# Softmax denominator matmul, projection bank rotation and engine instruction order in the attention phase

A Trainium2 kernel in raw Bass, reviewed for correctness before it was run.

## The reference

~~~python
import numpy as np
import jax
import jax.numpy as jnp
def _softmax(x, axis=-1):
    return jax.nn.softmax(x, axis=axis)
def _gelu(x):
    return jax.nn.gelu(x, approximate=True)
def _silu(x):
    return jax.nn.silu(x)
def _sigmoid(x):
    return jax.nn.sigmoid(x)
def _layernorm(x, axis=-1, eps=1e-05):
    m = jnp.mean(x, axis=axis, keepdims=True)
    v = jnp.var(x, axis=axis, keepdims=True)
    return (x - m) / jnp.sqrt(v + eps)
def _scatter_add(tgt, idx, src, axis=0):
    return tgt.at[idx].add(src)
def _segment_sum(src, seg, n):
    return jax.ops.segment_sum(src, seg, n)
kernel_name = 'mk_seq_preln_d1_jaxref_r4_123956'
def setup_inputs(seed: int=0):
    np.random.seed(seed)
    _w = jnp.asarray
    def _L0_attn_setup():
        import jax, jax.numpy as jnp
        import numpy as np
        B, S, D, H = (4, 1024, 256, 16)
        DH = D // H
        key = jax.random.key(seed)
        ks = jax.random.split(key, 6)
        std = 0.02
        return {'hidden_states': jax.random.normal(ks[0], (B, S, D), jnp.float32), 'Wq': jax.random.normal(ks[1], (D, D), jnp.float32) * std, 'bq': jnp.zeros((D,), jnp.float32), 'Wqa': jax.random.normal(ks[2], (D, H), jnp.float32) * std, 'bqa': jnp.zeros((H,), jnp.float32), 'Wk': jax.random.normal(ks[3], (D, D), jnp.float32) * std, 'bk': jnp.zeros((D,), jnp.float32), 'Wka': jax.random.normal(ks[4], (D, H), jnp.float32) * std, 'bka': jnp.zeros((H,), jnp.float32), 'Wt': jax.random.normal(ks[5], (D, D), jnp.float32) * std, 'bt': jnp.zeros((D,), jnp.float32)}
    _L0_attn_in = _L0_attn_setup()
    def _L0_ffn_setup():
        import jax, jax.numpy as jnp
        import numpy as np
        D, H, O, E, TOPK = (256, 1024, 256, 8, 2)
        B, S = (4, 256)
        key = jax.random.key(seed)
        ks = jax.random.split(key, 12)
        std = 0.02
        return {'hidden_states': jax.random.normal(ks[0], (B, S, D), dtype=jnp.float32), 'norm_weight': jnp.ones((D,), dtype=jnp.float32), 'router_w': jax.random.normal(ks[1], (E, D), dtype=jnp.float32) * std, 'sw1': jax.random.normal(ks[2], (D, H), dtype=jnp.float32) * (1.0 / np.sqrt(D)), 'sb1': jnp.zeros((H,), dtype=jnp.float32), 'sw2': jax.random.normal(ks[3], (H, O), dtype=jnp.float32) * (1.0 / np.sqrt(H)), 'sb2': jnp.zeros((O,), dtype=jnp.float32), 'ew1': jax.random.normal(ks[4], (E, D, H), dtype=jnp.float32) * (1.0 / np.sqrt(D)), 'eb1': jnp.zeros((E, H), dtype=jnp.float32), 'ew2': jax.random.normal(ks[5], (E, H, O), dtype=jnp.float32) * (1.0 / np.sqrt(H)), 'eb2': jnp.zeros((E, O), dtype=jnp.float32)}
    _L0_ffn_in = _L0_ffn_setup()
    _d = {'L0_attn_hidden_states': _L0_attn_in['hidden_states'], 'L0_attn_Wq': _L0_attn_in['Wq'], 'L0_attn_bq': _L0_attn_in['bq'], 'L0_attn_Wqa': _L0_attn_in['Wqa'], 'L0_attn_bqa': _L0_attn_in['bqa'], 'L0_attn_Wk': _L0_attn_in['Wk'], 'L0_attn_bk': _L0_attn_in['bk'], 'L0_attn_Wka': _L0_attn_in['Wka'], 'L0_attn_bka': _L0_attn_in['bka'], 'L0_attn_Wt': _L0_attn_in['Wt'], 'L0_attn_bt': _L0_attn_in['bt'], 'L0_ffn_norm_weight': _L0_ffn_in['norm_weight'], 'L0_ffn_router_w': _L0_ffn_in['router_w'], 'L0_ffn_sw1': _L0_ffn_in['sw1'], 'L0_ffn_sb1': _L0_ffn_in['sb1'], 'L0_ffn_sw2': _L0_ffn_in['sw2'], 'L0_ffn_sb2': _L0_ffn_in['sb2'], 'L0_ffn_ew1': _L0_ffn_in['ew1'], 'L0_ffn_eb1': _L0_ffn_in['eb1'], 'L0_ffn_ew2': _L0_ffn_in['ew2'], 'L0_ffn_eb2': _L0_ffn_in['eb2']}
    _x0 = _d['L0_attn_hidden_states']
    _d['L0_attn_hidden_states'] = jax.random.normal(jax.random.fold_in(jax.random.key(seed), 1), (2, 2048, 256), dtype=_x0.dtype)
    del _x0
    return _d
def reference(L0_attn_hidden_states, L0_attn_Wq, L0_attn_bq, L0_attn_Wqa, L0_attn_bqa, L0_attn_Wk, L0_attn_bk, L0_attn_Wka, L0_attn_bka, L0_attn_Wt, L0_attn_bt, L0_ffn_norm_weight, L0_ffn_router_w, L0_ffn_sw1, L0_ffn_sb1, L0_ffn_sw2, L0_ffn_sb2, L0_ffn_ew1, L0_ffn_eb1, L0_ffn_ew2, L0_ffn_eb2):
    def _L0_attn_ref(hidden_states, Wq, bq, Wqa, bqa, Wk, bk, Wka, bka, Wt, bt):
        import jax, jax.numpy as jnp
        import numpy as np
        B, S, D, H = (4, 1024, 256, 16)
        DH = D // H
        b, s, dm = hidden_states.shape
        h = bqa.shape[0]
        dh = dm // h
        scale = 1.0 / np.sqrt(dh)
        mixed_q = hidden_states @ Wq + bq
        mixed_k = hidden_states @ Wk + bk
        q_score = (mixed_q @ Wqa + bqa) * scale
        q_w = jax.nn.softmax(q_score, axis=1)
        pooled_q = jnp.einsum('bsh,bshd->bhd', q_w, mixed_q.reshape(b, s, h, dh))
        pooled_q = pooled_q.reshape(b, 1, dm)
        mixed_qk = mixed_k * pooled_q
        k_score = (mixed_qk @ Wka + bka) * scale
        k_w = jax.nn.softmax(k_score, axis=1)
        pooled_k = jnp.einsum('bsh,bshd->bhd', k_w, mixed_qk.reshape(b, s, h, dh))
        wv = pooled_k[:, None, :, :] * mixed_q.reshape(b, s, h, dh)
        wv = wv.reshape(b, s, dm)
        return wv @ Wt + bt + mixed_q
    def _L0_ffn_ref(hidden_states, norm_weight, router_w, sw1, sb1, sw2, sb2, ew1, eb1, ew2, eb2):
        import jax, jax.numpy as jnp
        import numpy as np
        D, H, O, E, TOPK = (256, 1024, 256, 8, 2)
        B, S = (4, 256)
        b, s, d = hidden_states.shape
        var = jnp.mean(jnp.square(hidden_states), axis=-1, keepdims=True)
        normed = hidden_states * jax.lax.rsqrt(var + 1e-08) * norm_weight
        shared = jnp.maximum(normed @ sw1 + sb1, 0.0) @ sw2 + sb2
        flat = normed.reshape(-1, d)
        T = flat.shape[0]
        probs = jax.nn.sigmoid(flat @ router_w.T)
        scores, idx = jax.lax.top_k(probs, TOPK)
        w = scores / (jnp.sum(scores, axis=-1, keepdims=True) + 1e-06)
        comb = jnp.zeros((T, E), dtype=flat.dtype)
        comb = comb.at[jnp.arange(T)[:, None], idx].add(w)
        h = jnp.maximum(jnp.einsum('td,edh->teh', flat, ew1) + eb1[None, :, :], 0.0)
        eo = jnp.einsum('teh,eho->teo', h, ew2) + eb2[None, :, :]
        routed = jnp.einsum('teo,te->to', eo, comb)
        return shared + routed.reshape(b, s, -1)
    x = L0_attn_hidden_states
    x = x + _L0_attn_ref(_layernorm(x, axis=-1), L0_attn_Wq, L0_attn_bq, L0_attn_Wqa, L0_attn_bqa, L0_attn_Wk, L0_attn_bk, L0_attn_Wka, L0_attn_bka, L0_attn_Wt, L0_attn_bt)
    x = x + _L0_ffn_ref(_layernorm(x, axis=-1), L0_ffn_norm_weight, L0_ffn_router_w, L0_ffn_sw1, L0_ffn_sb1, L0_ffn_sw2, L0_ffn_sb2, L0_ffn_ew1, L0_ffn_eb1, L0_ffn_ew2, L0_ffn_eb2)
    return x
_drawn_inputs = setup_inputs
def setup_inputs(seed=0):
    import zlib
    import numpy as np
    out = dict(_drawn_inputs(seed))
    spreads = {'L0_attn_bq': (0.0, 0.1),
     'L0_attn_bqa': (0.0, 2.0),
     'L0_attn_bk': (0.0, 0.624),
     'L0_attn_bka': (0.0, 2.0),
     'L0_attn_bt': (0.0, 0.1),
     'L0_ffn_norm_weight': (1.0, 0.2),
     'L0_ffn_sb1': (0.0, 0.1),
     'L0_ffn_sb2': (0.0, 0.1),
     'L0_ffn_eb1': (0.0, 0.1),
     'L0_ffn_eb2': (0.0, 0.1)}
    factors = {'L0_attn_Wqa': 47.661, 'L0_attn_Wk': 25.165, 'L0_attn_Wka': 33.281, 'L0_attn_Wt': 5.296}
    for name, (base, spread) in spreads.items():
        noise = np.random.default_rng([zlib.crc32(name.encode()), seed]).standard_normal(out[name].shape)
        drawn = base * np.exp(spread * noise) if base else spread * noise
        out[name] = jnp.asarray(drawn.astype(out[name].dtype))
    for name, factor in factors.items():
        out[name] = (out[name] * factor).astype(out[name].dtype)
    return out
~~~

## The kernel before

This version passed the check below.

Parts that the change does not touch are left out, as marked.

~~~python
from contextlib import ExitStack
import numpy as np
import concourse.bass as bass
from concourse import mybir
ALU = mybir.AluOpType
ACT = mybir.ActivationFunctionType
F32 = mybir.dt.float32
F32R = mybir.dt.float32r
BF16 = mybir.dt.bfloat16
I32 = mybir.dt.int32
U32 = mybir.dt.uint32
X = mybir.AxisListType.X
P = 128
D, KD = 256, 2
H, MH = 1024, 8
E = 8
NH = 16
B, S = 2, 2048
T = B * S
NT = T // P
CH = 4
NC = NT // CH
GRP = [(0, 8), (8, 16), (16, 24), (24, 32)]
ZGRP = [(0, 8), (8, 16), (16, 24), (24, 32)]
ROWS = {"S": 4, "A": 4, "B": 2, "C": 1}
PATTERN = "BACABBACABACABBACABACACABAC"
NA, NBT, NCT = (PATTERN.count(k) for k in "ABC")
SLOTS = NA + NBT + NCT
UNITS = 4 * NA + 2 * NBT + NCT
ROW_B, ROW_C, ROW_END = 4 * NA * P, (4 * NA + 2 * NBT) * P, UNITS * P
SH = NT // 4
SA = 5
SZ = SH - SA
FIND = 2
CW = 72
NP = 2 * NT
PAIRS = 8
MAXU = T // P
W2 = KD * H
EPS_LN, EPS_RMS, EPS_W = 1e-5, 1e-8, 1e-6
SCALE = float(D // NH) ** -0.5
C_ID, C_TRI, C_ONE = 0, P, 2 * P
C_EYE = 3 * P
C_HM = C_EYE + KD * D
C_IOTA = C_HM + KD * NH
C_SCAN = C_IOTA + NT * E
C_THR = C_SCAN + E * NT
C_RHO = C_THR + E * MAXU
C_CUM = C_RHO + SLOTS * E
C_LANE = C_CUM + 3 * E
C_TILE = C_LANE + P
C_ROW = C_TILE + NP
C_HILO = C_ROW + 1
C_ALL = C_HILO + 1
A_WQT = 0
A_WQA = KD * D
A_WKA = A_WQA + KD * 32
A_BQ = A_WKA + KD * 32
A_BK = A_BQ + KD
A_RW = A_BK + KD
A_BQA = A_RW + KD * 32
A_BKA = A_BQA + 1
A_WQ = A_BKA + 1
A_WK, A_WT, A_WKT = A_WQ + KD * D, A_WQ + 2 * KD * D, A_WQ + 3 * KD * D
A_ALL = A_WKT + KD * D
def build(nc, x, consts, attn, norm, bt, wpack, b1pack, b2pack, out):
    with ExitStack() as ctx:
        def sb(name, shape, dt=F32):
            return ctx.enter_context(nc.sbuf_tensor(name, shape, dt))
        def ps(name, shape):
            return ctx.enter_context(nc.psum_tensor(name, shape, F32))
        def sem(name):
            return ctx.enter_context(nc.semaphore(name))
        zs = nc.dram_tensor("token_in", [T, D], F32).ap()
        ys = nc.dram_tensor("token_out", [2 * T, D], F32).ap()
        x_sb = sb("x_sb", [P, NT, D])
        with ExitStack() as experts:
            w3 = experts.enter_context(nc.sbuf_tensor("w3", [P, 2, W2], F32R))
        with ExitStack() as projection:
            xlow = projection.enter_context(nc.sbuf_tensor("xlow", [P, SH, KD, 512], F32R))
# ... lines 81 to 109 left out
        with ExitStack() as routing:
            routing.enter_context(nc.sbuf_tensor("two_slots", [P, 2, 2, W2], F32))
            unit_hot = [routing.enter_context(nc.sbuf_tensor(f"unit_hot{i}", [P, PAIRS, CW], BF16)) for i in range(2)]
            value_hot = [routing.enter_context(nc.sbuf_tensor(f"value_hot{i}", [P, PAIRS, 2, CW], BF16)) for i in range(2)]
            ones_hot = routing.enter_context(nc.sbuf_tensor("ones_hot", [P, NT * E], BF16))
            tri_hot = routing.enter_context(nc.sbuf_tensor("tri_hot", [P, 2, P], BF16))
# ... lines 116 to 121 left out
        with ExitStack() as routing:
            lane_hot = routing.enter_context(nc.sbuf_tensor("lane_hot", [P, 2, PAIRS, P], BF16))
        xin = sb("xin", [P, 2, 4, D])
        with ExitStack() as projection:
            projection.enter_context(nc.sbuf_tensor("mixes", [P, B, KD, D], F32))
            mhl = projection.enter_context(nc.sbuf_tensor("mhl", [P, 2, KD, D], F32R))
# ... lines 128 to 141 left out
        with ExitStack() as early:
            z_sb = early.enter_context(nc.sbuf_tensor("z_sb", [P, NT, D], F32))
            att = early.enter_context(nc.sbuf_tensor("att", [P, A_ALL], F32))
            cpair = early.enter_context(nc.sbuf_tensor("cpair", [P, B, D], F32R))
            one2 = early.enter_context(nc.sbuf_tensor("one2", [P, P], F32R))
            stats = early.enter_context(nc.sbuf_tensor("stats", [P, NT, 6], F32))
            ssum, sdif, sm2, mean, var, vare, rstd, nmr = (
                early.enter_context(nc.sbuf_tensor(name, [P, NT], F32))
                for name in ("ssum", "sdif", "sm2", "mean", "var", "vare", "rstd", "nmr"))
            gk = early.enter_context(nc.sbuf_tensor("gk", [P, KD, B, 32], F32))
            pool_sb = early.enter_context(nc.sbuf_tensor("pool_sb", [P, B, KD, NH], F32))
# ... lines 153 to 156 left out
        RING = 4
# ... lines 158 to 184 left out
        lgT = flat[:, 0:1024].rearrange("p (r n) -> p r n", r=2)
        x_rows = x.rearrange("b (p t) d -> b p t d", p=P)
        out_rows = out.rearrange("b (p t) d -> b p t d", p=P)
        def tiles_of(rows, a, z):
            b = a * B // NT
            return rows[b][:, a - b * NT // B:z - b * NT // B, :]
        zs_rows = zs.rearrange("(n p) d -> p n d", p=P)
        ys_rows = ys.rearrange("(k n p) d -> k p n d", k=2, p=P)
        lanes = cst[:, C_LANE:C_LANE + P].rearrange("p (o j) -> p o j", o=1)
        tiles = cst[:, C_TILE:C_TILE + NP].rearrange("p (n o) -> p n o", o=1)
        C_POOL, C_HEAD = 0, D
        C_FOLD, C_SB, C_SUM, C_MAX = 0, 2 * P, 2 * P, 3 * P
        def wide(ap, n):
            return ap.rearrange("p (o n) -> p o n", o=1).to_broadcast([ap.shape[0], P // n, n])
        first_loaded = [sem(f"first_loaded{n}") for n in range(CH)]
        x_loaded = [sem(f"x_loaded{c}") for c in range(NC)]
        cst_loaded, table_loaded, att_loaded, fold_loaded = sem("cst_loaded"), sem("table_loaded"), sem("att_loaded"), sem("fold_loaded")
        nw_loaded, bt_loaded, rw_ready = sem("nw_loaded"), sem("bt_loaded"), sem("rw_ready")
        raw_loaded = [sem("raw_loaded0"), sem("raw_loaded1")]
        b1_loaded, b2_loaded = [sem("b1_loaded0"), sem("b1_loaded1")], [sem("b2_loaded0"), sem("b2_loaded1")]
# ... lines 205 to 220 left out
        fold_ps, aq_ready = sem("fold_ps"), sem("aq_ready")
        def by_batch(name):
            return [sem(f"{name}{b}") for b in range(B)]
        score_ps, rowmax_ready, rowmaxT_ps = by_batch("score_ps"), by_batch("rowmax_ready"), by_batch("rowmaxT_ps")
        headmax_ready, max_ps, bias_ready = by_batch("headmax_ready"), by_batch("max_ps"), by_batch("bias_ready")
        prob_ready, probT_ps, probT_ready = by_batch("prob_ready"), by_batch("probT_ps"), by_batch("probT_ready")
        pooled_ps, rsum_ready, pooled_div = by_batch("pooled_ps"), by_batch("rsum_ready"), by_batch("pooled_div")
        pooledT_ps, pooled_sb, headed_ps = by_batch("pooledT_ps"), by_batch("pooled_sb"), by_batch("headed_ps")
        gk_ready, key_ps, key_ready = by_batch("gk_ready"), by_batch("key_ps"), by_batch("key_ready")
        mix_ready, m_ps, m_ready, crow_ready = by_batch("mix_ready"), by_batch("m_ps"), by_batch("m_ready"), by_batch("crow_ready")
        proj_ps, x1_ready = sem("proj_ps"), sem("x1_ready")
        xhigh_ready, xlow_ready = sem("xhigh_ready"), sem("xlow_ready")
        m_low, crow_ps = by_batch("m_low"), by_batch("crow_ps")
        var2_ready, zscale_ready = sem("var2_ready"), sem("zscale_ready")
        z_even, z_odd, zT_ps, zT_ready = sem("z_even"), sem("z_odd"), sem("zT_ps"), sem("zT_ready")
# ... lines 236 to 245 left out
        NG = len(kinds)
# ... lines 247 to 252 left out
        use = [min(max(g - SA + 1, 0), SLOTS + 1) for g in range(NG)]
        nth = [kinds[:g].count(kinds[g]) for g in range(NG)]
        late_w1 = [g > 0 and kinds[g - 1] + kinds[g] == "CA" for g in range(NG)]
        slot_of = [nth[g] + {"A": 0, "B": NA, "C": NA + NBT}[kinds[g]] for g in range(SA, SA + SLOTS)]
        unit_of = [{"A": 4 * nth[g], "B": 4 * NA + 2 * nth[g], "C": 4 * NA + 2 * NBT + nth[g]}[kinds[g]]
                   for g in range(SA, SA + SLOTS)]
        high_by_dve = [j < 4 if g == 0 else kinds[g] in "BC" or (g >= SA + SLOTS and j % 4 == 3) for g in range(NG) for j in range(2 * nrow[g])]
        casts = [sum(high_by_dve[:i + 1]) for i in range(L0[NG - 1] + 2 * nrow[-1])]
        QX = Q0[SA + SLOTS] - Q0[SA]
        rows_of_side = [sum(nrow[SA + i] for i in range(j + 1) if i % 2 == j % 2) for j in range(SLOTS)]
        by_dve = [t for a, z in GRP for t in range(a, z) if t % 2 == 0 or (z <= 16 and t == z - 1)]
        by_act = [t for t in range(NT) if t not in by_dve]
        block = ctx.enter_context(nc.Block())
        @block.sync
        def _(sp):
# ... lines 268 to 283 left out
            sp.dma_start(cst[:, C_EYE:C_ALL], consts[:, C_EYE:C_ALL]).then_inc(table_loaded, 16)
            sp.dma_start(bt_bc[:, :], bt.to_broadcast([P, D])).then_inc(bt_loaded, 16)
            def matrix(u, h, e):
                if u >= 1:
# ... lines 288 to 293 left out
            def down_bias(u, e):
                two = b2pack[e:e + 1, :] if isinstance(e, int) else b2pack[bass.ds(e, 1), :]
                sp.dma_start(b2[:, u % 2, :], two.to_broadcast([P, D])).then_inc(b2_loaded[u % 2], 16)
            matrix(0, 0, E)
            matrix(0, 1, E)
            up_bias(0, E)
            down_bias(0, E)
            sp.dma_start(b2s[:, :], b2pack[E:E + 1, :].to_broadcast([P, D])).then_inc(bias_loaded, 16)
            for c in range(NC):
                sp.wait_ge(z_even, 2 * (c + 1))
# ... lines 304 to 389 left out
        def _(pe):
# ... lines 391 to 394 left out
            def turn_rows(q):
                for t in (2 * q, 2 * q + 1):
                    if t in by_dve:
                        pe.wait_ge(xn_even, by_dve.index(t) + 1)
                    else:
                        pe.wait_ge(xn_odd, by_act.index(t) + 1)
                if q >= 2:
                    pe.wait_ge(xnT_ready, q - 1)
# ... lines 403 to 441 left out
            def turn_max(b, r):
                pe.wait_ge(rowmax_ready[b], r + 1)
                nc.tensor.transpose(psD[0:1, b, 0:P], small[:, b, 1:2], ident).then_inc(rowmaxT_ps[b], 1)
            def spread_max(b, r):
                pe.wait_ge(headmax_ready[b], r + 1)
                for g in range(4):
                    last = mm(psD[32 * g:32 * g + 32, b, C_MAX:C_MAX + P], mrow[0:1, b, :], ones[0:1, 0:P],
                              start=True, stop=True)
                last.then_inc(max_ps[b], 1)
            def turn_probs(b, r):
                pe.wait_ge(prob_ready[b], r + 1)
                for j in range(4):
                    last = nc.tensor.transpose(psU[:, 2 + b, j * P:(j + 1) * P], prob[:, b, j * P:(j + 1) * P], ident)
                last.then_inc(probT_ps[b], 1)
            def pool_rows(b, r):
                pe.wait_ge(probT_ready[b], r + 1)
                for j in range(4):
                    for g in range(4):
                        mm(psD[32 * g:32 * g + 32, b, C_POOL:C_POOL + D], eT[:, b, j, g, :],
                           z_sb[:, b * (S // P) + 4 * g + j, :], start=(j == 0), stop=(j == 3))
                mm(psD[:, b, C_SUM:C_SUM + P], sel, small[:, b, 5:6].to_broadcast([P, P]), start=True, stop=True).then_inc(pooled_ps[b], 1)
            def turn_pooled(b, r):
                pe.wait_ge(pooled_div[b], r + 1)
                for k in range(KD):
                    last = nc.tensor.transpose(psD[:, b, C_POOL + k * P:C_POOL + (k + 1) * P],
                                               pooled[:, b, k * P:(k + 1) * P], ident)
                last.then_inc(pooledT_ps[b], 1)
            def project_pooled(b, r):
                pe.wait_ge(pooled_sb[b], r + 1)
                pe.wait_ge(att_loaded, 16)
                wmat = (wq, wk)[r]
                for n in range(KD):
                    for k in range(KD):
                        last = mm(psD[:, b, C_HEAD + n * P:C_HEAD + (n + 1) * P], wmat[:, k, n * P:(n + 1) * P],
                                  wide(pool_sb[:, b, k, :], NH), start=(k == 0), stop=(k == KD - 1))
                last.then_inc(headed_ps[b], 1)
            def mix(b):
                pe.wait_ge(mix_ready[b], 1)
                for k in range(KD):
                    for n in range(KD):
                        last = mm(psU[:, b, k * D:(k + 1) * D], wqT[:, n, k * P:(k + 1) * P], gt[:, b, n, :],
                                  start=(n == 0), stop=(n == KD - 1))
                last.then_inc(m_ps[b], 1)
                for n in range(KD):
                    last = mm(psD[0:32, b, 0:D], bqrep[:, n, :], gt[:, b, n, :], start=(n == 0), stop=(n == KD - 1))
                last.then_inc(crow_ps[b], 1)
            proj_bank = [2 * ((q + 1) % 2) if q < NT // 4 else q % 4 for q in range(NT // 2)]
            def project(q):
                before = [p for p in range(q) if proj_bank[p] == proj_bank[q]]
                if before:
                    pe.wait_ge(x1_ready, before[-1] + 1)
                b = 2 * q // (NT // B)
                if q % (NT // 4) == 0:
                    pe.wait_ge(m_ready[b], 1)
                pair = psU[:, proj_bank[q], :].rearrange("p (t n) -> p t n", t=2)
                n = q // 2
                cols = [slice((2 * q + tt) % 4 * P, ((2 * q + tt) % 4 + 1) * P) for tt in range(2)]
# ... lines 499 to 511 left out
                if q % (NT // 4) == 0:
                    pe.wait_ge(crow_ready[b], 1)
                last = mm(pair, one2[:, :], cpair[:, b:b + 1, :].to_broadcast([P, 2, D]), start=False, stop=True)
                last.then_inc(proj_ps, 1)
            def turn_z(q):
                pe.wait_ge(z_even, q + 1)
                pe.wait_ge(z_odd, q + 1)
                if q >= 2:
                    pe.wait_ge(zT_ready, q - 1)
                for tt in range(2):
                    for k in range(KD):
                        last = nc.tensor.transpose(psT[:, q % 2, k * 256 + tt * P:k * 256 + (tt + 1) * P],
                                                   z_sb[:, 2 * q + tt, k * P:(k + 1) * P], ident)
                last.then_inc(zT_ps, 1)
            def router(b):
                pe.wait_ge(zT_ready, (b + 1) * NT // 4)
                pe.wait_ge(rw_ready, 1)
                for k in range(KD):
                    for g in range(4):
# ... lines 531 to 534 left out
            def ranks():
                pe.wait_ge(onehot_ready, 1)
                mm(psT[:, 1, 0:NT * E], tri_hot[:, 0, :], ones_hot[:], start=True, stop=True)
                mm(psT[:, 1, NT * E:2 * NT * E], tri_hot[:, 1, :], ones_hot[:], start=True, stop=True).then_inc(rank_ps, 1)
            def turn(j):
                pe.wait_ge(xin_loaded[j % 2], 16 * rows_of_side[j])
# ... lines 541 to 648 left out
            score(0, 0)
            busy(psU[:, 3, 0:256], 1)
            turn_max(0, 0)
            turn_rows(8)
            spread_max(0, 0)
            turn_rows(9)
            turn_rows(10)
            turn_probs(0, 0)
            turn_rows(11)
            pool_rows(0, 0)
            busy(psU[:, 3, 0:256], 1)
            turn_pooled(0, 0)
            project_pooled(0, 0)
            turn_rows(12)
            turn_rows(13)
# ... lines 664 to 666 left out
            turn_rows(15)
            turn_max(0, 1)
            busy(psU[:, 3, 0:256], 1)
            spread_max(0, 1)
            score(1, 0)
            turn_probs(0, 1)
            turn_max(1, 0)
            pool_rows(0, 1)
            spread_max(1, 0)
            pe.wait_ge(xnT_ready, NT // 2)
            busy(psT[:, 0, 0:256], 1)
            turn_pooled(0, 1)
            turn_probs(1, 0)
            project_pooled(0, 1)
            pool_rows(1, 0)
            mix(0)
            turn_pooled(1, 0)
            project(0)
            project_pooled(1, 0)
            project(1)
            fold_key(1)
            project(2)
            score(1, 1)
            project(3)
            turn_max(1, 1)
            project(4)
            spread_max(1, 1)
            project(5)
            turn_probs(1, 1)
            project(6)
            pool_rows(1, 1)
            turn_z(0)
            turn_z(1)
            turn_pooled(1, 1)
            project_pooled(1, 1)
            project(7)
            mix(1)
            turn_z(2)
            project(8)
            turn_z(3)
# ... lines 707 to 720 left out
            pe.wait_ge(w_lo[0], 1)
            pe.wait_ge(x1_ready, NT // 2 - 3)
            up(0, 0, (0,))
            turn_z(10)
            turn_z(11)
            pe.wait_ge(x1_ready, NT // 2 - 2)
            up(0, 0, (1,))
            pe.wait_ge(x1_ready, NT // 2 - 1)
            up(0, 0, (2,))
            turn_z(12)
            turn_z(13)
            pe.wait_ge(x1_ready, NT // 2)
            up(0, 0, (3,))
            turn_z(14)
# ... lines 735 to 757 left out
        def _(act):
            copy = ACT.Copy
            def rows_out(q):
                act.wait_ge(xnT_ps, q + 1)
                nc.scalar.activation(xT[:, q // 2, :, q % 2 * 256:(q % 2 + 1) * 256],
                                     psT[:, q % 2, :].rearrange("p (k n) -> p k n", k=KD),
                                     copy).then_inc(xnT_ready, 1)
            def normalise_odd(i):
                act.wait_ge(nmr_ready, i + 1)
                for t in [t for t in by_act if GRP[i][0] <= t < GRP[i][1]]:
                    nc.scalar.activation(z_sb[:, t, :], x_sb[:, t, :], ACT.Identity, bias=nmr[:, t:t + 1],
                                         scale=rstd[:, t:t + 1]).then_inc(xn_odd, 1)
            def z_rows(a, z):
                act.wait_ge(nmr2_ready, a // 8 + 1)
                for t in range(a, z):
                    nc.scalar.activation(z_sb[:, t, :], x_sb[:, t, :], ACT.Identity, bias=nmr[:, t:t + 1],
                                         scale=zscale[:, t:t + 1]).then_inc(z_odd if t % 2 else z_even, 1)
            def split_hi(h, u, slot):
                act.wait_ge(raw_loaded[h], 16 * (u + 1))
                for half in (slice(0, W2 // 2), slice(W2 // 2, W2)):
                    nc.scalar.activation(whi[slot][:, half], raw[:, h, half], copy).then_inc(w_hi[h], 1)
            def exponentials(b, r):
                act.wait_ge(bias_ready[b], r + 1)
                nc.scalar.activation(prob[:, b, :], psU[:, b, :], ACT.Exp, bias=small[:, b, 4:5], scale=SCALE,
                                     accum_out=small[:, b, 5:6]).then_inc(prob_ready[b], 1)
            def probs_out(b, r):
                act.wait_ge(probT_ps[b], r + 1)
                nc.scalar.activation(eT[:, b].rearrange("p i g h -> p (i g h)"), psU[:, 2 + b, :],
                                     copy).then_inc(probT_ready[b], 1)
            def pooled_out(b, r):
                act.wait_ge(rsum_ready[b], r + 1)
                nc.scalar.activation(pooled[:, b, :], psD[:, b, C_POOL:C_POOL + D], copy,
                                     scale=small[:, b, 6:7]).then_inc(pooled_div[b], 1)
            def mix_out(b):
                act.wait_ge(m_ps[b], 1)
                nc.scalar.activation(mhl[:, 0].rearrange("p k n -> p (k n)"), psU[:, b, :], copy).then_inc(m_ready[b], 1)
            def rows_high(n):
                act.wait_ge(xnT_ready, 2 * (n + 1))
                nc.scalar.activation(xhigh[n // 4][:, n % 4].rearrange("p k n -> p (k n)"),
                                     xT[:, n].rearrange("p k n -> p (k n)"), copy).then_inc(xhigh_ready, 1)
            def z_out(q):
                act.wait_ge(zT_ps, q + 1)
                for k in range(KD):
                    last = nc.scalar.activation(xT[:, q // 2, k, q % 2 * 256:(q % 2 + 1) * 256], psT[:, q % 2, k * 256:(k + 1) * 256],
                                                copy, scale=nw[:, k:k + 1])
                last.then_inc(zT_ready, 1)
            def logits_out(r):
                act.wait_ge(logits_ps, r + 1)
                nc.scalar.activation(lgT[:, r, :], psD[:, r, :], copy).then_inc(logits_sb, 1)
            def turned_hi(g):
                rows = nrow[g] * P
                if kinds[g] == "S":
                    if g:
                        act.wait_ge(up_ps, G0[g])
                    else:
                        act.wait_ge(z_stored[0], 32)
                    for k in range(KD):
                        last = nc.scalar.activation(xhl[:, k, 0, :], xT[:, nth[g], k, :], copy)
                else:
                    act.wait_ge(blkT_ps, g - SA + 1)
                    for k in range(KD):
                        last = nc.scalar.activation(xhl[:, k, 0, 0:rows], psT[:, k, 0:rows], copy, scale=nw[:, k:k + 1])
                last.then_inc(xhi_ready, 1)
            def rows_outs(first, end):
                for q in range(first, end):
                    rows_out(q)
            def z_outs(first, end):
                for q in range(first, end):
                    z_out(q)
# ... lines 827 to 848 left out
            probs_out(1, 0)
            pooled_out(1, 0)
            mix_out(0)
            for n in range(4, 8):
                rows_high(n)
            split_hi(0, 0, 0)
            exponentials(1, 1)
            probs_out(1, 1)
            z_rows(0, 8)
            act.wait_ge(nw_loaded, 16)
            z_out(0)
            pooled_out(1, 1)
            z_out(1)
            mix_out(1)
            z_outs(2, 4)
            z_rows(8, 16)
            z_outs(4, 6)
            split_hi(1, 0, 1)
            z_outs(6, 8)
            turned_hi(0)
            z_rows(16, 24)
            z_outs(8, 10)
            def evict(g, j):
                u, rows, per = use[g], nrow[g] * P, 4 // nrow[g]
                n = G0[g] + j
                act.wait_ge(up_ps, n + 1)
                if n >= 4:
                    act.wait_ge(hlo_ready, lows_before[n - 4] + 1)
                if kinds[g] == "C" and j < 2:
                    nc.scalar.activation(hid[:, n % 4, :], psU[:, n % 4, :], copy).then_inc(hid_ready, 1)
                    return
                for i in range(per):
# ... lines 881 to 888 left out
            def hidden(g):
                act.wait_ge(b1_loaded[use[g] % 2], 16 * (use[g] // 2 + 1))
                for j in range(steps[g]):
                    evict(g, j)
            z_outs(10, 12)
            logits_out(0)
            act.wait_ge(b1_loaded[0], 16)
            act.wait_ge(z_stored[1], 32)
            act.wait_ge(z_stored[2], 32)
            evict(0, 0)
            evict(0, 1)
# ... lines 900 to 905 left out
            def row_values(i):
                act.wait_ge(unit_hot_ready, i + 1)
                nc.scalar.activation(value_hot[i % 2][:, :, 0, :], unit_hot[i % 2][:], copy,
                                     scale=cst[:, C_ROW:C_ROW + 1]).then_inc(value_hot_ready, 1)
            for r in range(2):
                act.wait_ge(lgT_ps, r + 1)
                nc.scalar.activation(
                    pr[:, r * 16:(r + 1) * 16, :].rearrange("p (g i) e -> p i g e", g=4),
                    psT[:, r, :].rearrange("p (i g e) -> p i g e", i=4, g=4)[:, :, :, 0:E],
                    ACT.Exp, scale=-1.0).then_inc(el_ready, 1)
            act.wait_ge(z_stored[3], 32)
            for j in range(4, 8):
                evict(0, j)
            for g in range(NG):
# ... lines 920 to 932 left out
                if g == FIND + 1:
                    row_values(6)
                    row_values(7)
                    act.wait_ge(found_ps, NP // PAIRS)
                if g == 0:
                    act.wait_ge(rank_ps, 1)
                    nc.scalar.activation(posm[:], psT[:, 1, 0:NT * E].rearrange("p (t e) -> p e t", e=E), copy)
                    nc.scalar.activation(tot[:], psT[:, 1, NT * E:2 * NT * E].rearrange("p (t e) -> p e t", e=E),
                                         copy).then_inc(rank_read, 1)
                if g + 1 < NG and use[g + 1] > use[g]:
                    u = use[g + 1]
                    if g == SA - 1:
                        split_hi(0, u, 2 * u % 4)
                        act.wait_ge(xlo_ready, RING)
                    else:
                        act.wait_ge(down_done, Q0[g])
                    split_hi(1, u, (2 * u + 1) % 4)
                    if u + 1 <= SLOTS + 1 and not late_w1[g + 1]:
                        act.wait_ge(up_ps, G0[g + 1])
                        split_hi(0, u + 1, 2 * (u + 1) % 4)
        @block.vector
        def _(dve):
# ... lines 955 to 959 left out
            V = nc.vector
# ... lines 961 to 987 left out
            def offsets(i):
                a, z = GRP[i]
                dve.wait_ge(rstd_ready, i + 1)
                V.scalar_tensor_tensor(nmr[:, a:z], mean[:, a:z], -1.0, rstd[:, a:z],
                                       ALU.mult, ALU.mult).then_inc(nmr_ready, 1)
            def normalise_even(a, z):
                for t in [t for t in by_dve if a <= t < z]:
                    V.tensor_scalar(z_sb[:, t, :], x_sb[:, t, :], mean[:, t:t + 1], rstd[:, t:t + 1],
# ... lines 996 to 1009 left out
            def row_max(b, r):
                dve.wait_ge(score_ps[b], r + 1)
                V.tensor_reduce(small[:, b, 1:2], psU[:, b, :], X, ALU.max).then_inc(rowmax_ready[b], 1)
            def head_max(b, r):
                dve.wait_ge(rowmaxT_ps[b], r + 1)
                V.tensor_reduce(mrow[0:1, b, :], psD[0:1, b, 0:P].rearrange("p (g h) -> p h g", g=4), X,
                                ALU.max).then_inc(headmax_ready[b], 1)
            def softmax_bias(b, r):
                dve.wait_ge(max_ps[b], r + 1)
                if r == 0:
# ... lines 1020 to 1023 left out
                link(V.tensor_tensor(small[:, b, 3:4], small[:, b, 0:1], small[:, b, 2:3], ALU.subtract))
                V.tensor_scalar(small[:, b, 4:5], small[:, b, 3:4], SCALE, None, ALU.mult).then_inc(bias_ready[b], 1)
            def first_lo(h, n):
                half = slice(n * W2 // 2, (n + 1) * W2 // 2)
                dve.wait_ge(w_hi[h], n + 1)
                last = V.tensor_tensor(wlo[h][:, half], raw[:, h, half], whi[h][:, half].bitcast(F32), ALU.subtract)
                if n:
                    last.then_inc(w_lo[h], 1)
            def reciprocal_sum(b, r):
                dve.wait_ge(pooled_ps[b], r + 1)
                V.reciprocal(small[:, b, 6:7], psD[:, b, C_SUM:C_SUM + 1]).then_inc(rsum_ready[b], 1)
            def add_groups(b, r):
                dve.wait_ge(pooledT_ps[b], r + 1)
                V.tensor_reduce(pool_sb[:, b], psD[:, b, C_POOL:C_POOL + D]
                                .rearrange("p (k g h) -> p k h g", k=KD, g=4)[:, :, 0:NH, :], X,
                                ALU.add).then_inc(pooled_sb[b], 1)
            def own_head(b, r):
# ... lines 1041 to 1070 left out
            def mix_low(b):
                dve.wait_ge(m_ready[b], 1)
                V.tensor_tensor(mhl[:, 1].rearrange("p k n -> p (k n)"), psU[:, b, :],
                                mhl[:, 0].rearrange("p k n -> p (k n)").bitcast(F32), ALU.subtract).then_inc(m_low[b], 1)
            def rows_low(n):
                dve.wait_ge(score_ps[n // 4], 2)
                dve.wait_ge(xhigh_ready, n + 1)
                V.tensor_tensor(xlow[:, n].rearrange("p k n -> p (k n)"), xT[:, n].rearrange("p k n -> p (k n)"),
                                xhigh[n // 4][:, n % 4].rearrange("p k n -> p (k n)").bitcast(F32),
                                ALU.subtract).then_inc(xlow_ready, 1)
            def add_rows(q):
                dve.wait_ge(proj_ps, q + 1)
                pair = x_sb[:, 2 * q:2 * q + 2, :]
                V.tensor_tensor(pair, psU[:, 2 * ((q + 1) % 2) if q < NT // 4 else q % 4, :]
                                .rearrange("p (t n) -> p t n", t=2), pair, ALU.add).then_inc(x1_ready, 1)
                dve.wait_ge(x1_ready, q + 1)
                V.bn_stats(stats[:, 2 * q, :], x_sb[:, 2 * q, :])
                link(V.bn_stats(stats[:, 2 * q + 1, :], x_sb[:, 2 * q + 1, :]))
            def second_moments_of(i):
                a, z = ZGRP[i]
                moments(a, z, True, var2_ready)
            def z_offsets(i):
                dve.wait_ge(zscale_ready, i + 1)
# ... lines 1094 to 1132 left out
            normalise_even(16, 20)
            head_max(0, 0)
            normalise_even(20, 24)
            softmax_bias(0, 0)
            stats_of(6)
            first_moments(3)
            reciprocal_sum(0, 0)
            offsets(3)
            normalise_even(24, 28)
            add_groups(0, 0)
            normalise_even(28, 32)
            dve.wait_ge(table_loaded, 16)
            pooled_query(0)
            folded_key(0)
            row_max(0, 1)
            head_max(0, 1)
            softmax_bias(0, 1)
            rows_low(0)
            row_max(1, 0)
            head_max(1, 0)
            rows_low(1)
            reciprocal_sum(0, 1)
            softmax_bias(1, 0)
            add_groups(0, 1)
            rows_low(2)
            pooled_key(0)
            reciprocal_sum(1, 0)
            rows_low(3)
            mix_low(0)
            dve.wait_ge(bt_loaded, 16)
            bias_row(0)
            add_groups(1, 0)
            add_rows(0)
            pooled_query(1)
            add_rows(1)
            folded_key(1)
            add_rows(2)
            row_max(1, 1)
            add_rows(3)
            head_max(1, 1)
            second_moments_of(0)
            softmax_bias(1, 1)
            add_rows(4)
            z_offsets(0)
            rows_low(4)
            add_rows(5)
            add_rows(6)
            reciprocal_sum(1, 1)
            V.tensor_copy(rwT.rearrange("p k n -> p (k n)"), rw_in).then_inc(rw_ready, 1)
            rows_low(5)
            add_groups(1, 1)
            rows_low(6)
            pooled_key(1)
            rows_low(7)
            add_rows(7)
            second_moments_of(1)
            mix_low(1)
            bias_row(1)
            z_offsets(1)
            add_rows(8)
            add_rows(9)
            add_rows(10)
            add_rows(11)
            second_moments_of(2)
            add_rows(12)
            add_rows(13)
            z_offsets(2)
            turned_lo(0)
            add_rows(14)
# ... lines 1202 to 1233 left out
            def out_rows_of(g, q):
                n, u = Q0[g] + q, use[g]
                if kinds[g] == "S":
# ... lines 1237 to 1239 left out
                    dve.wait_ge(down_done, n + 1)
                    V.tensor_tensor(row, psD[:, n % 2, 0:D], row, ALU.add).then_inc(out_done, 1)
                else:
                    y = n - Q0[SA]
# ... lines 1244 to 1246 left out
                    if y >= 4:
                        dve.wait_ge(y_stored[y % 4], 16 * (y // 4))
                    V.tensor_tensor(row, psD[:, n % 2, 0:D], b2[:, u % 2, :], ALU.add).then_inc(out_done, 1)
            def half_lo(h, u, n):
                half = slice(n * W2 // 2, (n + 1) * W2 // 2)
# ... lines 1252 to 1410 left out
            def hot(i):
# ... lines 1412 to 1415 left out
                V.tensor_tensor(unit_hot[i % 2][:], lanes[:, :, 0:CW].to_broadcast([P, PAIRS, CW]),
                                unit.to_broadcast([P, PAIRS, CW]), ALU.is_equal).then_inc(unit_hot_ready, 1)
                V.tensor_tensor(lane_hot[:, i % 2], lanes.to_broadcast([P, PAIRS, P]),
                                lane.to_broadcast([P, PAIRS, P]), ALU.is_equal)
                dve.wait_ge(unit_hot_ready, i + 1)
                V.tensor_tensor(value_hot[i % 2][:, :, 1, :], unit_hot[i % 2][:],
                                tiles[:, pair].to_broadcast([P, PAIRS, CW]), ALU.mult).then_inc(lane_hot_ready, 1)
            def rows_of_slots():
                dve.wait_ge(found_ps, NP // PAIRS)
# ... lines 1425 to 1496 left out
def constants():
# ... lines 1498 to 1505 left out
    c[:, C_IOTA:C_IOTA + NT * E] = np.tile(np.arange(E), NT)
    c[:, C_SCAN:C_SCAN + E * NT] = np.tile(np.arange(NT) > 0, E)
    c[:, C_THR:C_THR + E * MAXU] = np.tile(np.arange(MAXU) * P, E)
    first = np.concatenate([np.arange(NA) * 4 * P, ROW_B + np.arange(NBT) * 2 * P, ROW_C + np.arange(NCT) * P])
    c[:, C_RHO:C_RHO + SLOTS * E] = np.repeat(first, E)
    c[:, C_CUM:C_CUM + 3 * E] = np.tile(np.arange(E) > 0, 3)
# ... lines 1512 to 1518 left out
def kernel(**inputs):
# ... lines 1520 to 1522 left out
    A, F = "L0_attn_", "L0_ffn_"
# ... lines 1524 to 1546 left out
    for name, v in arrays.items():
        v = np.ascontiguousarray(v)
        feeds["in_" + name] = v
        args.append(nc.dram_tensor("in_" + name, v.shape, mybir.dt.from_np(v.dtype), kind="ExternalInput").ap())
    out = nc.dram_tensor("out", (B, S, D), F32, kind="ExternalOutput").ap()
# ... lines 1552 to 1554 left out
~~~

## The change

The change takes the softmax denominator out of the pooling step. A separate `sum_probs` matmul follows the probability transposes and writes a PSUM bank that is idle at that moment, so the reciprocal can overlap the pooling matmuls. Projections 6 and 7 move to other `psU` banks through a shared `proj_bank` table. The PE, ACT and DVE programs are reordered so that batch 1's pooling chain no longer waits behind unrelated row work.

~~~diff
--- before.py
+++ after.py
@@ -187,14 +187,16 @@
         out_rows = out.rearrange("b (p t) d -> b p t d", p=P)
         def tiles_of(rows, a, z):
             b = a * B // NT
             return rows[b][:, a - b * NT // B:z - b * NT // B, :]
+        def sums(b, r):
+            return psT[:, 0, 0:P] if (b, r) == (1, 1) else psU[:, b, 0:P]
         zs_rows = zs.rearrange("(n p) d -> p n d", p=P)
         ys_rows = ys.rearrange("(k n p) d -> k p n d", k=2, p=P)
         lanes = cst[:, C_LANE:C_LANE + P].rearrange("p (o j) -> p o j", o=1)
         tiles = cst[:, C_TILE:C_TILE + NP].rearrange("p (n o) -> p n o", o=1)
         C_POOL, C_HEAD = 0, D
-        C_FOLD, C_SB, C_SUM, C_MAX = 0, 2 * P, 2 * P, 3 * P
+        C_FOLD, C_SB, C_MAX = 0, 2 * P, 3 * P
         def wide(ap, n):
             return ap.rearrange("p (o n) -> p o n", o=1).to_broadcast([ap.shape[0], P // n, n])
         first_loaded = [sem(f"first_loaded{n}") for n in range(CH)]
         x_loaded = [sem(f"x_loaded{c}") for c in range(NC)]
@@ -224,8 +226,9 @@
         score_ps, rowmax_ready, rowmaxT_ps = by_batch("score_ps"), by_batch("rowmax_ready"), by_batch("rowmaxT_ps")
         headmax_ready, max_ps, bias_ready = by_batch("headmax_ready"), by_batch("max_ps"), by_batch("bias_ready")
         prob_ready, probT_ps, probT_ready = by_batch("prob_ready"), by_batch("probT_ps"), by_batch("probT_ready")
         pooled_ps, rsum_ready, pooled_div = by_batch("pooled_ps"), by_batch("rsum_ready"), by_batch("pooled_div")
+        sum_ps = by_batch("sum_ps")
         pooledT_ps, pooled_sb, headed_ps = by_batch("pooledT_ps"), by_batch("pooled_sb"), by_batch("headed_ps")
         gk_ready, key_ps, key_ready = by_batch("gk_ready"), by_batch("key_ps"), by_batch("key_ready")
         mix_ready, m_ps, m_ready, crow_ready = by_batch("mix_ready"), by_batch("m_ps"), by_batch("m_ready"), by_batch("crow_ready")
         proj_ps, x1_ready = sem("proj_ps"), sem("x1_ready")
@@ -255,8 +258,9 @@
         late_w1 = [g > 0 and kinds[g - 1] + kinds[g] == "CA" for g in range(NG)]
         slot_of = [nth[g] + {"A": 0, "B": NA, "C": NA + NBT}[kinds[g]] for g in range(SA, SA + SLOTS)]
         unit_of = [{"A": 4 * nth[g], "B": 4 * NA + 2 * nth[g], "C": 4 * NA + 2 * NBT + nth[g]}[kinds[g]]
                    for g in range(SA, SA + SLOTS)]
+        proj_bank = [2, 0, 2, 0, 2, 0, 1, 2] + [q % 4 for q in range(NT // 4, NT // 2)]
         high_by_dve = [j < 4 if g == 0 else kinds[g] in "BC" or (g >= SA + SLOTS and j % 4 == 3) for g in range(NG) for j in range(2 * nrow[g])]
         casts = [sum(high_by_dve[:i + 1]) for i in range(L0[NG - 1] + 2 * nrow[-1])]
         QX = Q0[SA + SLOTS] - Q0[SA]
         rows_of_side = [sum(nrow[SA + i] for i in range(j + 1) if i % 2 == j % 2) for j in range(SLOTS)]
@@ -452,15 +456,18 @@
                 pe.wait_ge(prob_ready[b], r + 1)
                 for j in range(4):
                     last = nc.tensor.transpose(psU[:, 2 + b, j * P:(j + 1) * P], prob[:, b, j * P:(j + 1) * P], ident)
                 last.then_inc(probT_ps[b], 1)
+            def sum_probs(b, r):
+                pe.wait_ge(prob_ready[b], r + 1)
+                mm(sums(b, r), sel, small[:, b, 5:6].to_broadcast([P, P]), start=True, stop=True).then_inc(sum_ps[b], 1)
             def pool_rows(b, r):
                 pe.wait_ge(probT_ready[b], r + 1)
                 for j in range(4):
                     for g in range(4):
-                        mm(psD[32 * g:32 * g + 32, b, C_POOL:C_POOL + D], eT[:, b, j, g, :],
+                        last = mm(psD[32 * g:32 * g + 32, b, C_POOL:C_POOL + D], eT[:, b, j, g, :],
                            z_sb[:, b * (S // P) + 4 * g + j, :], start=(j == 0), stop=(j == 3))
-                mm(psD[:, b, C_SUM:C_SUM + P], sel, small[:, b, 5:6].to_broadcast([P, P]), start=True, stop=True).then_inc(pooled_ps[b], 1)
+                last.then_inc(pooled_ps[b], 1)
             def turn_pooled(b, r):
                 pe.wait_ge(pooled_div[b], r + 1)
                 for k in range(KD):
                     last = nc.tensor.transpose(psD[:, b, C_POOL + k * P:C_POOL + (k + 1) * P],
@@ -476,17 +483,18 @@
                                   wide(pool_sb[:, b, k, :], NH), start=(k == 0), stop=(k == KD - 1))
                 last.then_inc(headed_ps[b], 1)
             def mix(b):
                 pe.wait_ge(mix_ready[b], 1)
+                if b:
+                    pe.wait_ge(x1_ready, proj_bank.index(1) + 1)
                 for k in range(KD):
                     for n in range(KD):
                         last = mm(psU[:, b, k * D:(k + 1) * D], wqT[:, n, k * P:(k + 1) * P], gt[:, b, n, :],
                                   start=(n == 0), stop=(n == KD - 1))
                 last.then_inc(m_ps[b], 1)
                 for n in range(KD):
                     last = mm(psD[0:32, b, 0:D], bqrep[:, n, :], gt[:, b, n, :], start=(n == 0), stop=(n == KD - 1))
                 last.then_inc(crow_ps[b], 1)
-            proj_bank = [2 * ((q + 1) % 2) if q < NT // 4 else q % 4 for q in range(NT // 2)]
             def project(q):
                 before = [p for p in range(q) if proj_bank[p] == proj_bank[q]]
                 if before:
                     pe.wait_ge(x1_ready, before[-1] + 1)
@@ -515,8 +523,10 @@
                 last.then_inc(proj_ps, 1)
             def turn_z(q):
                 pe.wait_ge(z_even, q + 1)
                 pe.wait_ge(z_odd, q + 1)
+                if q == 0:
+                    pe.wait_ge(rsum_ready[1], 2)
                 if q >= 2:
                     pe.wait_ge(zT_ready, q - 1)
                 for tt in range(2):
                     for k in range(KD):
@@ -653,8 +663,9 @@
             spread_max(0, 0)
             turn_rows(9)
             turn_rows(10)
             turn_probs(0, 0)
+            sum_probs(0, 0)
             turn_rows(11)
             pool_rows(0, 0)
             busy(psU[:, 3, 0:256], 1)
             turn_pooled(0, 0)
@@ -669,16 +680,18 @@
             busy(psU[:, 3, 0:256], 1)
             spread_max(0, 1)
             score(1, 0)
             turn_probs(0, 1)
+            sum_probs(0, 1)
             turn_max(1, 0)
             pool_rows(0, 1)
             spread_max(1, 0)
             pe.wait_ge(xnT_ready, NT // 2)
             busy(psT[:, 0, 0:256], 1)
             turn_pooled(0, 1)
+            project_pooled(0, 1)
             turn_probs(1, 0)
-            project_pooled(0, 1)
+            sum_probs(1, 0)
             pool_rows(1, 0)
             mix(0)
             turn_pooled(1, 0)
             project(0)
@@ -692,13 +705,14 @@
             project(4)
             spread_max(1, 1)
             project(5)
             turn_probs(1, 1)
+            sum_probs(1, 1)
             project(6)
             pool_rows(1, 1)
             turn_z(0)
+            turn_pooled(1, 1)
             turn_z(1)
-            turn_pooled(1, 1)
             project_pooled(1, 1)
             project(7)
             mix(1)
             turn_z(2)
@@ -784,8 +798,9 @@
                 act.wait_ge(probT_ps[b], r + 1)
                 nc.scalar.activation(eT[:, b].rearrange("p i g h -> p (i g h)"), psU[:, 2 + b, :],
                                      copy).then_inc(probT_ready[b], 1)
             def pooled_out(b, r):
+                act.wait_ge(pooled_ps[b], r + 1)
                 act.wait_ge(rsum_ready[b], r + 1)
                 nc.scalar.activation(pooled[:, b, :], psD[:, b, C_POOL:C_POOL + D], copy,
                                      scale=small[:, b, 6:7]).then_inc(pooled_div[b], 1)
             def mix_out(b):
@@ -853,16 +868,18 @@
                 rows_high(n)
             split_hi(0, 0, 0)
             exponentials(1, 1)
             probs_out(1, 1)
-            z_rows(0, 8)
+            z_rows(0, 4)
+            pooled_out(1, 1)
+            z_rows(4, 8)
             act.wait_ge(nw_loaded, 16)
-            z_out(0)
-            pooled_out(1, 1)
-            z_out(1)
+            z_outs(0, 2)
             mix_out(1)
-            z_outs(2, 4)
-            z_rows(8, 16)
+            z_out(2)
+            z_rows(8, 10)
+            z_out(3)
+            z_rows(10, 16)
             z_outs(4, 6)
             split_hi(1, 0, 1)
             z_outs(6, 8)
             turned_hi(0)
@@ -1029,10 +1046,10 @@
                 last = V.tensor_tensor(wlo[h][:, half], raw[:, h, half], whi[h][:, half].bitcast(F32), ALU.subtract)
                 if n:
                     last.then_inc(w_lo[h], 1)
             def reciprocal_sum(b, r):
-                dve.wait_ge(pooled_ps[b], r + 1)
-                V.reciprocal(small[:, b, 6:7], psD[:, b, C_SUM:C_SUM + 1]).then_inc(rsum_ready[b], 1)
+                dve.wait_ge(sum_ps[b], r + 1)
+                V.reciprocal(small[:, b, 6:7], sums(b, r)[:, 0:1]).then_inc(rsum_ready[b], 1)
             def add_groups(b, r):
                 dve.wait_ge(pooledT_ps[b], r + 1)
                 V.tensor_reduce(pool_sb[:, b], psD[:, b, C_POOL:C_POOL + D]
                                 .rearrange("p (k g h) -> p k h g", k=KD, g=4)[:, :, 0:NH, :], X,
@@ -1080,9 +1097,9 @@
                                 ALU.subtract).then_inc(xlow_ready, 1)
             def add_rows(q):
                 dve.wait_ge(proj_ps, q + 1)
                 pair = x_sb[:, 2 * q:2 * q + 2, :]
-                V.tensor_tensor(pair, psU[:, 2 * ((q + 1) % 2) if q < NT // 4 else q % 4, :]
+                V.tensor_tensor(pair, psU[:, proj_bank[q], :]
                                 .rearrange("p (t n) -> p t n", t=2), pair, ALU.add).then_inc(x1_ready, 1)
                 dve.wait_ge(x1_ready, q + 1)
                 V.bn_stats(stats[:, 2 * q, :], x_sb[:, 2 * q, :])
                 link(V.bn_stats(stats[:, 2 * q + 1, :], x_sb[:, 2 * q + 1, :]))
@@ -1137,22 +1154,22 @@
             stats_of(6)
             first_moments(3)
             reciprocal_sum(0, 0)
             offsets(3)
+            add_groups(0, 0)
             normalise_even(24, 28)
-            add_groups(0, 0)
-            normalise_even(28, 32)
             dve.wait_ge(table_loaded, 16)
             pooled_query(0)
+            normalise_even(28, 32)
             folded_key(0)
             row_max(0, 1)
             head_max(0, 1)
             softmax_bias(0, 1)
             rows_low(0)
             row_max(1, 0)
+            reciprocal_sum(0, 1)
             head_max(1, 0)
             rows_low(1)
-            reciprocal_sum(0, 1)
             softmax_bias(1, 0)
             add_groups(0, 1)
             rows_low(2)
             pooled_key(0)
@@ -1167,32 +1184,32 @@
             add_rows(1)
             folded_key(1)
             add_rows(2)
             row_max(1, 1)
+            rows_low(4)
+            head_max(1, 1)
             add_rows(3)
-            head_max(1, 1)
+            softmax_bias(1, 1)
             second_moments_of(0)
-            softmax_bias(1, 1)
             add_rows(4)
             z_offsets(0)
-            rows_low(4)
+            reciprocal_sum(1, 1)
             add_rows(5)
+            V.tensor_copy(rwT.rearrange("p k n -> p (k n)"), rw_in).then_inc(rw_ready, 1)
             add_rows(6)
-            reciprocal_sum(1, 1)
-            V.tensor_copy(rwT.rearrange("p k n -> p (k n)"), rw_in).then_inc(rw_ready, 1)
+            add_groups(1, 1)
             rows_low(5)
-            add_groups(1, 1)
-            rows_low(6)
             pooled_key(1)
-            rows_low(7)
             add_rows(7)
             second_moments_of(1)
             mix_low(1)
             bias_row(1)
             z_offsets(1)
             add_rows(8)
+            rows_low(6)
             add_rows(9)
             add_rows(10)
+            rows_low(7)
             add_rows(11)
             second_moments_of(2)
             add_rows(12)
             add_rows(13)
~~~

## The check

The check is the build for the chip, then a run in the instruction-level simulator with its race detector on. The run must end, and the outputs must be finite and agree with the reference within bounds. The ways it can end:

A. it passes
B. a data race: two accesses to the same memory (SBUF, PSUM or DRAM) that nothing orders, a PSUM bank conflict among them
C. a semaphore race: a wait that different increments can meet, or an increment or clear that is not ordered with a wait and can change what the wait sees
D. deadlock or hang: instructions wait on each other for ever, whether the build finds the cycle, the simulator stops, or the run times out
E. NaN or inf turns up in an output or on the way
F. wrong values: finite, but they differ from the reference by more than the check allows
G. a read of memory that was never written or still holds another tile's data, or an access out of bounds
H. the build refuses the kernel: no space, an operand or instruction that the hardware rules do not allow, or a check of the builder such as low-precision accumulation
I. the chip stops the program with an error

## The review, before the run

**Denominator banks.** `sums(b, r)` is `psU[:, b, 0:P]` except for (1,1), which is `psT[:, 0, 0:P]`.
- `sum_probs` waits `prob_ready[b] >= r + 1`. `exponentials` has then finished reading `psU[:, b, :]` and has written `small[:, b, 5:6]`. `row_max` is earlier still, through `bias_ready`.
- DVE reads the sum after `sum_ps`. The next PE writers of these banks are score(0,1), mix(0) and score(1,1). Each follows a `turn_pooled`, which waits `pooled_div`, and ACT raises that only after `rsum_ready`. The reciprocal's read is therefore ordered before the overwrite.
- For (1,1), PE has already waited `xnT_ready, NT // 2`, so ACT is done with `psT[:, 0]`. The next writer, `turn_z(0)`, has the new `pe.wait_ge(rsum_ready[1], 2)`.
- No accumulation group is open in a target bank when the sum's `start=True` clears it.

**Split of `pooled_ps`.** The reciprocal no longer implies that pooling is finished. `pooled_out` now waits both `pooled_ps` and `rsum_ready`, which also protects `eT` before the next `probs_out`. `small[:, b, 5:6]` is rewritten by `exponentials(b, 1)` only after `pooled_out(b, 0)`, hence after the sum matmul read it. `small[:, b, 6:7]` is rewritten after `add_groups(b, 0)`, hence after ACT read it.

**Projection banks** are 2,0,2,0,2,0,1,2, then 0,1,2,3 twice.
- project(6) enters bank 1 with an empty `before`. `sum_probs(1, 1)` precedes it on PE and has waited `prob_ready[1] >= 2`, so the scores are consumed.
- mix(1) overwrites bank 1 after `x1_ready >= 7`, which is add_rows(6).
- project(7) waits 5 (add_rows(4), bank 2), project(8) waits 6, project(9) waits 7 and project(10) waits 8.
- Mix(1)'s readers before project(9) are ordered as in the old version, where project(9) also used bank 1. `add_rows` uses the same table.

**Deadlock, first half.** `add_groups(0, 0)` now precedes `normalise_even(24, 28)`. PE reaches turn_pooled(0,0) after turn_rows(11), which needs only tiles 22 and 23. offsets(3) still precedes it. Tiles 28 and 30 are normalised on DVE before `folded_key(0)`, and tiles 29 and 31 on ACT in `normalise_odd(3)`, after `pooled_out(0, 0)`, so turn_rows(14) cannot block score(0,1).

**Deadlock, second half.**
- reciprocal_sum(1,1) needs project(5), which needs `x1_ready >= 4`; add_rows(3) is earlier on DVE.
- turn_z(0) and turn_z(1) need tiles 0 to 3, given by z_rows(0,4).
- turn_pooled(1,1) needs pooled_out(1,1), right after that on ACT.
- add_groups(1,1) follows add_rows(6), and project(6) is already issued.
- mix(1) needs pooled_key(1), then project_pooled(1,1), which precedes it on PE.
- z_rows(8,10) needs z_offsets(1), then mix_low(1), then mix_out(1), all earlier.
- rows_low(6) follows add_rows(8) and feeds project(12). rows_low(7) follows add_rows(10) and feeds project(14). Neither closes a cycle.

**Counts.** The z_rows splits give 4//8+1=1, 8//8+1=2 and 10//8+1=2, as before. `z_even` and `z_odd` totals are unchanged. `sum_ps[b]` receives two increments, and its waits are for 1 and 2.

**Later `rows_low`.** xT[:, 6] and xT[:, 7] are overwritten by z_out(12) and later, which depend on `last_z_rows()`, after every rows_low.

**Numerics and operands.** The operands of the sum are the same, fp32, 128 columns in one bank. The reciprocal takes one PSUM input. The Trainium skill's PSUM page asks for ordering by bank and quadrant, and the orders above meet that.

**Least trusted place:** the `V.tensor_copy(rwT...)` after `reciprocal_sum(1, 1)`. It used to follow pool_rows(1,1) through `pooled_ps`; now it follows only the sum matmul. If `rwT` shared bytes with `eT[:, 1]`, this would be a race. Its allocation is not shown and nothing visible indicates an overlap. `sel` is also read slightly earlier, but still behind `prob_ready[0]`.

A 77%, B 12%, C 1%, D 4%, E 1%, F 2%, G 1%, H 1%, I 1%.

Forecast: A

## The result

The version passed the check. It also gave the right result on a Trainium2 chip.

## Which parts matter

Each of these was run through the same check:

- the change without its part at lines 1141 to 1195 (from `normalise_even(24, 28)`) of the kernel before: passed the check

## Why

The evidence fits a version in which every PSUM bank that gained a new use also has an order between its new reader and its next writer.

**Reading the sum during pooling.** `sum_probs` comes before `pool_rows` on PE, so DVE may read the sum while PE writes `psD[:, b]`. The two do not meet in one bank because `sums(b, r)` lies in `psU` or `psT`. Moving the matmul earlier but leaving its output in `psD[:, b]` would have put a VectorE read beside TensorE writes in one bank and the same quadrants. The Trainium skill's PSUM page describes that as a collision even at different columns.

**The exception for (1,1).** `project(6)` directly follows `sum_probs(1, 1)` on PE, and `proj_bank[6]` is 1. Had the sum stayed in `psU[:, 1, 0:P]`, the projection could have overwritten it before the reciprocal: no earlier projection uses bank 1, so `before` is empty. `psT[:, 0, 0:P]` avoids this. ACT has finished with `psT[:, 0]` after `pe.wait_ge(xnT_ready, NT // 2)`.

**The next writer of `psT[:, 0]`.** `turn_z(0)` writes those columns. Its waits on `z_even` and `z_odd` follow from `z_rows(0, 4)`, which needs `z_offsets(0)`. In the new DVE program `reciprocal_sum(1, 1)` comes after `z_offsets(0)`, so those waits do not cover the read. `pe.wait_ge(rsum_ready[1], 2)` does. Waiting for 1 would already be met by (1,0) and would leave a race.

**The split completion.** Before, the reciprocal waited for `pooled_ps`, so `rsum_ready` implied that pooling was done. Now it waits for `sum_ps`. The new `act.wait_ge(pooled_ps[b], r + 1)` restores the order for ACT's read of `psD`. Without it ACT could read unfinished pooled rows.

**Bank 1 for projection 6, then `mix(1)`.** `mix(1)` waits for `x1_ready >= 7`, the completion of the add in `add_rows(6)`. On DVE, `pooled_key(1)` also follows `add_rows(6)`, which itself waits for `x1_ready`. If `pooled_key` raises `mix_ready`, as the names suggest, the explicit wait is a second guard. PE and DVE use the same `proj_bank` list; a stale formula in `add_rows` would have read bank 2 for q = 6 and bank 0 for q = 7.

**Cross-engine order.** On ACT, `mix_out(1)` stands before `z_rows(8, 10)`. On DVE, `mix_low(1)`, which waits for `m_ready[1]`, stands before `z_offsets(1)`. Placing `z_rows(8, 10)` ahead of `mix_out(1)` would have made ACT wait for `z_offsets(1)` while DVE waited for ACT.

**The run with a part left out.** With the old DVE order from `normalise_even(24, 28)` on, the rest of the change still passed. The new PE and ACT programs therefore do not need that reordering to pass this check, and the full version passed with it. In the old order `reciprocal_sum(1, 1)` followed `add_rows(6)`; `project(6)` precedes `turn_z(0)` on PE, so the new wait closes no cycle there either.

**Not settled.** No run removed the new waits, the `psT` exception or the bank table, so the slips above are not run. The bodies of `pooled_key`, `z_offsets`' tail and parts of the three programs are left out; the orders through them rest on names and on the pass.

## On a chip

The Trainium skill's PSUM page says that the hardware does not arbitrate a bank collision but raises an error, with reads returning wrong data. Here a chip run also gave the right result; that is one more observation, not a proof for every timing.

## The review in hindsight

The forecast was right. The deciding step was following each sum to the next writer of its bank. For (1,1) this found the guard, "`turn_z(0)`, has the new `pe.wait_ge(rsum_ready[1], 2)`", and for the split semaphore it found that `pooled_out` now waits for both `pooled_ps` and `rsum_ready`.

The place it trusted least, the earlier `V.tensor_copy(rwT...)`, turned out harmless. The full version passed with the copy moved and the left-out run passed with it in its old place. The review had rightly said that the allocation could not be seen.

One small gap: it did not say why (1,1) needs a different bank from the other three sums, which is `project(6)` entering `psU[:, 1]` with no wait on an earlier user of that bank, since its `before` is empty. That did not affect the forecast.

## What to carry to other kernels

When one completion semaphore is split in two, find every consumer that relied on the old one for both facts and check that it now waits for each. When a result moves to a borrowed PSUM bank, name the next writer of that bank for every trip and the wait that holds it until the read is done. Check that the wait's value cannot already be met by an earlier trip. When engine programs are reordered, check each moved wait against what the other engine still has in front of the matching increment.
